# A change to a kernel

A Trainium2 kernel in raw Bass for eight cores. Each change is traced through the code before it is run; then its result is given, and at the end why.

## The kernel

This version passes the check below. Parts that the changes do not touch are left out, as marked.

~~~python
import numpy as np
import concourse.bass as bass
import concourse.mybir as mybir
from concourse.bass_utils import run_bass_kernel_spmd
from contextlib import ExitStack
F32 = mybir.dt.float32
BF16 = mybir.dt.bfloat16
AF = mybir.ActivationFunctionType
ALU = mybir.AluOpType
AX = mybir.AxisListType
P, D, S = 128, 1024, 2048
DC, FC, NSUB = 8, 32, 8
NT, T = 4, 512
NEXP, SLOT, ES = 16, 64, 1024
# ... lines 15 to 18 left out
EBLK = 384
ESLOT = 8
BCOLS = 104
# ... lines 22 to 24 left out
C_EPST, C_EPSS, C_EPS2 = 88, 89, 90
C_SG, C_SB = 91, 99
C_MX, C_NM, C_SM, C_S1, C_RS = 0, 8, 16, 24, 26
C_MXB, C_NMB, C_SMB, C_S1B, C_RSB = 32, 40, 44, 52, 56
FC_NG, FC_NB, FC_SG, FC_SB, FC_SCALE, FC_M1, FC_M2 = 0, 8, 16, 24, 32, 40, 41
H_Z, H_E0, H_R0, H_E1, H_R1 = 12288, 14336, 14848, 15360, 15872
H_QF = (8192, 10240, 6144)
HB_EO, HB_DT, HB_SE, HB_XT, HB_EW = 0, 4096, 8192, 16384, 16384
# ... lines 33 to 41 left out
        for kind in "kvq":
# ... lines 43 to 52 left out
UNITS = [x for i in range(NSUB) for x in layer_units(i)]
AT = {x: u for u, x in enumerate(UNITS)}
NU = len(UNITS)
LAYER = NU // NSUB
UBANK, UBEFORE, AFTER_KVQ = [], [], {}
_in = {}
for _u, _x in enumerate(UNITS):
    _k = _u % LAYER
# ... lines 61 to 67 left out
for _x in UNITS:
    _kind = "o" if _x[0] == "d" else _x[0]
# ... lines 70 to 73 left out
        for j, kind in ((1, "k"), (2, "v"), (0, "q")):
# ... lines 75 to 81 left out
        for tiles in (((2,), (3,)) if i == NSUB - 1 and g == 1 else (both,)):
# ... lines 83 to 85 left out
BLOCKS = [x for i in range(NSUB) for x in layer_blocks(i)]
BLOCK = {x[0]: b for b, x in enumerate(BLOCKS)}
DRAM = [i * NBLK + x[1] for i in range(NSUB) for x in layer_blocks(i)]
DONE = [max(AT[y] for y in x[2]) for x in BLOCKS]
LAST = 2 * NSUB
END_TILES = [(LAST, 0), (LAST, 1), (LAST + 1, 0), (LAST + 1, 1), (LAST, 2), (LAST + 1, 2), (LAST, 3), (LAST + 1, 3)]
END_PAIRS = [(LAST, t, p) for p in range(4) for t in (0, 1)]
END_PAIRS += [(LAST + 1, t, p) for t in (0, 1) for p in range(4)]
END_PAIRS += [(LAST, 2, p) for p in range(4)] + [(LAST, 3, 0), (LAST, 3, 1)]
END_PAIRS += [(LAST + 1, 2, p) for p in range(4)] + [(LAST, 3, 2), (LAST, 3, 3)]
# ... lines 96 to 120 stand in the diff
    return FC if u < NU and UNITS[u][0] == "d" else DC
def later(u, count):
    while count > 0:
        u += 1
        count -= matmuls(u)
    return u
# ... lines 127 to 147 stand in the diff
        _list.sort(key=lambda x: pair_no(*x))
S0 = next(u for u in ROWS if ROWS[u] == (LAST, 0))
S2 = AT[("d", NSUB - 1, 0, 2)]
S3 = AT[("d", NSUB - 1, 0, 3)]
GROUPS = ((0, 1, 2, 3), (4, 5, 6), (7,))
YS = [("y", n, c, t) for n in range(2) for t in range(NT) for c in range(DC)]
# ... lines 154 to 194 left out
    for kind in "ts":
# ... lines 196 to 209 left out
PARTS = list(expert_units())
# ... lines 211 to 217 left out
for _x in PARTS:
    _kind = _x[0]
# ... lines 220 to 223 left out
    elif _kind == "b":
        BANK[_x] = 2 * (_x[1] % 2) + _x[2]
    elif _kind == "y":
        BANK[_x] = _turn % 4
        _turn += 1
    else:
        BANK[_x] = {"g": 4, "u": 5, "t": 6 + _x[-1], "s": 6 + _x[-1], "r": 6 + _x[-1], "c": 6 + _x[1] % 2,
# ... lines 231 to 236 stand in the diff
    ximg = nc.dram_tensor("ximg", [P, DC * S], F32, kind="ExternalInput").ap()
    wblk = nc.dram_tensor("wblk", [NSUB * NBLK, P, 1024], F32, kind="ExternalInput").ap()
    bblob = nc.dram_tensor("bblob", [P, NSUB * BCOLS], F32, kind="ExternalInput").ap()
    ident = nc.dram_tensor("ident", [P, P], F32, kind="ExternalInput").ap()
    seimg = nc.dram_tensor("seimg", [P, DC * ES], F32, kind="ExternalInput").ap()
    ewblk = nc.dram_tensor("ewblk", [EBLK, P, 2048], F32, kind="ExternalInput").ap()
    fcb = nc.dram_tensor("fcb", [P, 48], F32, kind="ExternalInput").ap()
    bgimg = nc.dram_tensor("bgimg", [P, 2560], F32, kind="ExternalInput").ap()
    selimg = nc.dram_tensor("selimg", [P, 1024], F32, kind="ExternalInput").ap()
    ewb = nc.dram_tensor("ewb", [EBLK, P, 2048], BF16).ap()
    seb = nc.dram_tensor("seb", [P, DC * ES], BF16).ap()
    bgb = nc.dram_tensor("bgb", [P, 2560], BF16).ap()
    xsp = nc.dram_tensor("xsp", [P, DC * 1024], F32).ap()
    y = nc.dram_tensor("y", [P, DC * S], F32, kind="ExternalOutput").ap()
    with ExitStack() as st:
        STREAM = st.enter_context(nc.sbuf_tensor("stream", [P, DC * S], F32))
        CONSTS = st.enter_context(nc.sbuf_tensor("consts", [P, 112], F32))
        IDENTB = st.enter_context(nc.sbuf_tensor("identb", [P, P], BF16))
        IDENTF = st.enter_context(nc.sbuf_tensor("identf", [P, P], F32))
        FCONST = st.enter_context(nc.sbuf_tensor("fconst", [P, 48], F32))
        XB = st.enter_context(nc.sbuf_tensor("xb", [P, DC * S], BF16))
        H = st.enter_context(nc.sbuf_tensor("h", [P, DC * S], F32))
        RING = st.enter_context(nc.sbuf_tensor("ring", [P, NSLOT * 1024], BF16))
        YB = st.enter_context(nc.sbuf_tensor("yb", [P, 4 * T], F32))
        SQ = st.enter_context(nc.sbuf_tensor("sq", [P, 4 * T], BF16))
        XP = st.enter_context(nc.sbuf_tensor("xp", [P, 2 * T], BF16))
        R = st.enter_context(nc.sbuf_tensor("rstd", [P, T], F32))
        MR = st.enter_context(nc.sbuf_tensor("mrstd", [P, T], F32))
        BIAS = st.enter_context(nc.sbuf_tensor("bias", [P, NSUB * BCOLS], F32))
        ONES = st.enter_context(nc.sbuf_tensor("ones", [P, P], BF16))
        PB = [st.enter_context(nc.psum_tensor(f"pb{j}", [P, T], F32)) for j in range(8)]
        HBF = H.ap().bitcast(BF16)
        XBF = XB.ap().bitcast(F32)
        SBF = STREAM.ap().bitcast(BF16)
        def sem(name):
            return st.enter_context(nc.semaphore(name))
        def ccol(c):
            return CONSTS[:, c:c + 1]
# ... lines 275 to 285 stand in the diff
        v_one, v_sg, p_u, p_stat = sem("v_one"), sem("v_sg"), sem("p_u"), sem("p_stat")
        a_k, a_q, v_kf, v_v, v_qf = sem("a_k"), sem("a_q"), sem("v_kf"), sem("v_v"), sem("v_qf")
        v_sum, a_z, v_att = sem("v_sum"), sem("a_z"), sem("v_att")
        a_g, v_r, a_sqp, v_xp, a_h = sem("a_g"), sem("v_r"), sem("a_sqp"), sem("v_xp"), sem("a_h")
        a_row, v_row, v_app, a_xb, v_aff = sem("a_row"), sem("v_row"), sem("v_app"), sem("a_xb"), sem("v_aff")
        a_x0, v_x0, a_xn = sem("a_x0"), sem("v_x0"), sem("a_xn")
        p_m, p_blk = sem("p_m"), sem("p_blk")
        v_x, a_x, v_mx, a_e, v_es, v_t, a_t = (sem("v_x"), sem("a_x"), sem("v_mx"), sem("a_e"), sem("v_es"),
                                               sem("v_t"), sem("a_t"))
        v_s, a_s, v_mb, a_f, v_fs, v_c = sem("v_s"), sem("a_s"), sem("v_mb"), sem("a_f"), sem("v_fs"), sem("v_c")
        a_gl, v_gu, v_gt, a_eo, v_y = sem("a_gl"), sem("v_gu"), sem("v_gt"), sem("a_eo"), sem("v_y")
        def bcol(i, c):
            return BIAS[:, i * BCOLS + c:i * BCOLS + c + 1]
        def hcols(c, n=T):
            return H[:, c:c + n]
        def att(c, t):
# ... lines 302 to 313 stand in the diff
            if t == 3:
                return H[:, 0:DC * T].rearrange("p (c s) -> p c s", c=DC)
            return XBF3[:, :, 0:T] if t < 2 else XBF3[:, :, T:2 * T]
        def xb(c, t):
            return XB[:, c * S + t * T: c * S + (t + 1) * T]
        def sums(t, j):
            return XBF3[:, 4 * j:4 * j + 4, t * 256:(t + 1) * 256].rearrange("p (c h) s -> p c h s", h=2)
        def quarters(x):
            return x.rearrange("p c (h s) -> p c h s", h=2)
        def ring(b):
            return RING[:, (b % NSLOT) * 1024:(b % NSLOT + 1) * 1024]
        def ew(b):
            if b < EMOVE:
                return SBF[:, (b % ESLOT) * 4096:(b % ESLOT) * 4096 + 2048]
            return HBF[:, HB_EW + (b % ESLOT) * 2048:HB_EW + (b % ESLOT + 1) * 2048]
        def loaded(b):
            if b < EMOVE:
                return ld_e[b % ESLOT], 16 * (b // ESLOT + 1)
# ... lines 332 to 343 stand in the diff
            return bank.ap().bitcast(BF16)[:, 0:1024]
        def e_slots(eb):
            return RING[:, RB_E + (eb % 2) * 2048:RB_E + (eb % 2 + 1) * 2048]
# ... lines 347 to 395 left out
        def msq_bank(t):
            return PB[4 + 2 * (t % 2)]
        def mean_bank(t):
# ... lines 399 to 415 stand in the diff
            sy.dma_start(out=x0_tile(1), in_=XI3[:, :, T:2 * T]).then_inc(ld_r[1], 16)
            sy.wait_ge(v_x0, 16)
            sy.dma_start(out=xsp.rearrange("p (c s) -> p c s", c=DC), in_=ST3[:, :, 0:2 * T]).then_inc(st_x, 16)
            sy.wait_ge(p_u, AT[("f", NSUB - 1, FC - 1, 3)] + 1)
# ... lines 420 to 433 stand in the diff
                if b == EMOVE:
                    sy.wait_ge(p_m, PART[("s", 7, 1)] + 1)
                if b == EMOVE + ESLOT:
                    sy.wait_ge(p_blk, EMOVE)
                    sy.dma_start(out=ST3[:, :, 0:2 * T],
                                 in_=xsp.rearrange("p (c s) -> p c s", c=DC)).then_inc(ld_rx, 16)
                if b >= ESLOT and not EMOVE <= b < EMOVE + ESLOT:
                    sy.wait_ge(p_blk, b - ESLOT + 1)
                sy.dma_start(out=ew(b), in_=ewb[b]).then_inc(loaded(b)[0], 16)
            Y3 = y.rearrange("p (c s) -> p c s", c=DC)
            for q in range(2):
                for t in range(NT):
                    sy.wait_ge(v_y, 64 + 16 * q + 4 * (t + 1))
                    sy.dma_start(out=Y3[:, 4 * q:4 * q + 4, t * T:(t + 1) * T],
# ... lines 448 to 455 stand in the diff
                gp.dma_start(out=ring(b), in_=wblk[DRAM[b]]).then_inc(ld_w[b % NSLOT], 16)
                for e in range(casts(b), casts(b + 1)):
                    gp.dma_start(out=ewb[e], in_=ewblk[e]).then_inc(ld_c, 16)
# ... lines 459 to 468 stand in the diff
            k = pair_no(n, t, p)
            te.wait_ge(a_sqp, k + 1)
            if p == 0 and tile_no(n, t) >= 2:
                te.wait_ge(v_row, 2 * BANK_TILE[tile_no(n, t)] + 2)
            if p == 0 and n % 2 == 1 and 0 < n < LAST and t < 2:
                for u in AFTER_KVQ[(n - 1) // 2][2 * t:2 * t + 2]:
                    te.wait_ge(emptied[UNITS[u][0]], NTH[UNITS[u]] + 1)
            for j in range(2):
# ... lines 477 to 488 stand in the diff
                    te.wait_ge(ld_w[b % NSLOT], 16 * (b // NSLOT + 1))
                return ring(b)
            for u in range(NU):
# ... lines 492 to 496 left out
                if kind in "kvq" and 18 <= u % LAYER < 26 and UBANK[u] in (4, 6):
                    te.wait_ge(v_row, 2 * tile_no(2 * i, 2 if UBANK[u] == 4 else 3) + 2)
                if kind in "kvq":
# ... lines 500 to 502 left out
                    for dc in range(DC):
                        last = mm(te, bank, w[:, dc * P:(dc + 1) * P], xb(dc, t), dc == 0, dc == DC - 1)
                    last.then_inc(p_u, 1)
                elif kind == "o":
# ... lines 507 to 518 left out
                    else:
                        if t == 2 and c == 0:
                            te.wait_ge(v_att, 16 * i + 16)
                        for hc in range(DC):
                            last = mm(te, bank, w[:, hc * P:(hc + 1) * P], att(hc, t), hc == 0, hc == DC - 1)
                        last.then_inc(p_u, 1)
                elif kind == "f":
# ... lines 526 to 528 left out
                    for dc in range(DC):
                        last = mm(te, bank, w[:, dc * P:(dc + 1) * P], xb(dc, t), dc == 0, dc == DC - 1)
                    last.then_inc(p_u, 1)
                else:
                    for q in range(4):
                        alone = i == NSUB - 1 and t >= 2
                        w = block((kind, i, t if alone else t - t % 2, c, q), alone or t % 2 == 0)
                        for j in range(8):
# ... lines 537 to 540 left out
                                te.wait_ge(a_h, NTH[("f", i, FC - 1, t)] + 1)
                            last = mm(te, bank, w[:, j * P:(j + 1) * P], h1(fc, t), fc == 0, fc == FC - 1)
# ... lines 543 to 548 stand in the diff
                    pe_stats(te, LAST + 1, 1, (u - S0 - 41) // 2)
                if u == S3 + 5:
                    for p in range(4):
                        pe_stats(te, LAST + 1, 2, p)
            pe_stats(te, LAST, 3, 3)
        def pe_experts(te):
# ... lines 555 to 564 left out
            for x in PARTS:
# ... lines 566 to 639 left out
                elif kind == "w":
                    _, p, dh, hf = x
                    te.wait_ge(v_gt, 2 * p + hf + 1)
                    for q in (2 * hf, 2 * hf + 1):
# ... lines 644 to 646 left out
                        for k in range(4):
                            for e in range(2):
                                o = (4 * q + k) * P + e * SLOT
                                last = mm(te, bank[e * SLOT:(e + 1) * SLOT, 0:T], YBB[:, o:o + SLOT],
# ... lines 651 to 653 left out
                    if hf == 1:
                        last = mm(te, bank[:, 0:T], pair_rows(dh, p), BDT[64 * dh:64 * dh + 48, :], False, True)
                else:
# ... lines 657 to 660 left out
                    for p in GROUPS[n]:
                        last = mm(te, bank[:, 0:T], HBF[:, HB_EO + p * D + c * P: HB_EO + p * D + (c + 1) * P],
                                  XB[:, p * S + t * T: p * S + (t + 1) * T], p == GROUPS[n][0], p == GROUPS[n][-1])
                if x in PART:
                    last.then_inc(p_m, 1)
        def act_squares(ac, n, t, p):
            k = pair_no(n, t, p)
            if n == LAST + 1:
# ... lines 669 to 683 stand in the diff
            elif k >= 2:
                ac.wait_ge(p_stat, k - 1)
# ... lines 686 to 694 stand in the diff
            ac.wait_ge(v_row, 2 * r + 1)
# ... lines 696 to 716 stand in the diff
                ac.activation(XB3[:, c:c + 1, t * T:(t + 1) * T], src, AF.Identity, bias=bcol(i, b + c),
                              scale=bcol(i, s + c)).then_inc(a_xb, 1)
        def act_x0(ac, t, c):
# ... lines 720 to 722 left out
            ac.activation(x, x, AF.Identity, bias=bcol(NSUB - 1, B_L2B + c)).then_inc(a_x0, 1)
        def act_xn(ac, t, c):
# ... lines 725 to 728 left out
            ac.activation(halves(XB3[:, c:c + 1, t * T:(t + 1) * T]), tmp[:, c % 4:c % 4 + 1], AF.Identity,
                          bias=FCONST[:, FC_NB + c:FC_NB + c + 1],
                          scale=FCONST[:, FC_NG + c:FC_NG + c + 1]).then_inc(a_xn, 1)
# ... lines 732 to 747 left out
        def act_z(ac, i, c, hf):
# ... lines 749 to 753 left out
                ac.wait_ge(v_att, k - 1)
            ac.activation(z, hcols(H_QF[c % 3] + 1024 * hf, 1024), AF.Ln, bias=ccol(C_EPSS),
# ... lines 756 to 779 stand in the diff
                kind, i, c, t = x
                bank = PB[UBANK[u]][:, 0:T]
                if kind == "k":
# ... lines 783 to 786 left out
                    ac.activation(hcols(H_R1), bank, AF.Relu, bias=bcol(i, B_BK + c)).then_inc(a_k, 1)
# ... lines 788 to 797 left out
                elif kind == "f":
                    ac.wait_ge(p_u, u + 1)
                    ac.activation(h1(c, t), bank, AF.Gelu_apprx_tanh, bias=bcol(i, B_B1 + c)).then_inc(a_h, 1)
                elif kind in "od":
                    n, b = (2 * i + 1, B_BO) if kind == "o" else (2 * i + 2, B_B2)
                    k = residual_no(n, t, c // 2)
                    ac.wait_ge(p_u, u + 1)
                    if u == S2:
# ... lines 806 to 814 stand in the diff
                    if n < LAST:
                        act_xb(ac, n, t, j)
                if u - 1 in ROWS:
# ... lines 818 to 823 stand in the diff
                if u == S3:
                    act_mean2(ac, LAST, 2)
                    act_rstd(ac, LAST, 2)
# ... lines 827 to 894 left out
        def dve_xp(ve, n, t, p):
            k = pair_no(n, t, p)
            if n == LAST + 1:
                ve.wait_ge(v_x0, 8 * t + 2 * p + 2)
            if (n, t) == (LAST + 1, 2):
                ve.wait_ge(v_x0, 24)
            elif k >= 2:
                ve.wait_ge(p_stat, k - 1)
            ve.tensor_tensor(xp_sum(n, t, p), tile_of(n, t, 2 * p, 2 * p + 1),
                             tile_of(n, t, 2 * p + 1, 2 * p + 2), ALU.add).then_inc(v_xp, 1)
        def dve_sum(ve, n, t, p):
            if p == 1:
                ve.tensor_tensor(sums(t, 0), quarters(xpair(t, 0)), quarters(xpair(t, 1)), ALU.add).then_inc(v_xs, 1)
            elif p > 1:
                ve.wait_ge(v_xs, xs_no(n, t, p - 1) + 1)
                ve.tensor_tensor(sums(t, 0), sums(t, 0), quarters(xpair(t, p)), ALU.add).then_inc(v_xs, 1)
        def dve_add(ve, n, t, p):
            if p == 0:
# ... lines 913 to 921 stand in the diff
                ve.wait_ge(p_stat, 4 * tile_no(n, t))
                ve.tensor_tensor(XP[:, T:2 * T].rearrange("p (h s) -> p h s", h=2), sums(t, 1)[:, 0], sums(t, 1)[:, 1],
                                 ALU.add)
                ve.tensor_tensor(XP[:, 0:T].rearrange("p (h s) -> p h s", h=2), sums(t, 0)[:, 0], sums(t, 0)[:, 1],
                                 ALU.add).then_inc(v_xp, 4)
        def dve_var(ve, n, t):
            ve.wait_ge(a_row, 3 * tile_no(n, t) + 1)
            ve.tensor_tensor(R[:], msq_bank(t)[:, 0:T], R[:], ALU.subtract).then_inc(v_row, 1)
        def dve_mr(ve, n, t):
            ve.wait_ge(a_row, 3 * tile_no(n, t) + 3)
            ve.tensor_tensor(MR[:], mean_bank(t)[:, 0:T], R[:], ALU.mult).then_inc(v_row, 1)
        def dve_apply(ve, n, t, j):
            r = tile_no(n, t)
            x = tile_of(n, t, 4 * (j // 2), 4 * (j // 2) + 4)
            out, rs, mrs = x, R[:].unsqueeze(1).broadcast_to([P, 4, T]), MR[:].unsqueeze(1).broadcast_to([P, 4, T])
            if (n, t) == (LAST + 1, 2):
                out, x = TMP3, halves(x)
                rs = R[:].rearrange("p (h s) -> p h s", h=2).unsqueeze(1).broadcast_to([P, 4, 2, T // 2])
                mrs = MR[:].rearrange("p (h s) -> p h s", h=2).unsqueeze(1).broadcast_to([P, 4, 2, T // 2])
            elif n == LAST + 1:
                out = YB3
            if j % 2 == 0:
                if n == LAST + 1:
                    if t < 2:
                        ve.wait_ge(v_r, 248)
                    elif t == 3:
                        ve.wait_ge(v_r, 256)
                    if (t, j) != (0, 0):
                        ve.wait_ge(a_xn, 8 * t + 2 * j)
                ve.tensor_tensor(out, x, rs, ALU.mult).then_inc(v_app, 1)
            else:
                ve.wait_ge(v_row, 2 * r + 2)
                ve.wait_ge(v_app, 4 * r + j)
                ve.tensor_tensor(out, out, mrs, ALU.subtract).then_inc(v_app, 1)
# ... lines 956 to 982 left out
        def dve_att(ve, i, c, hf):
            k = 16 * i + 2 * c + hf
            if c == 6 and hf == 0:
                ve.wait_ge(v_att, 16 * i + 12)
            ve.wait_ge(a_z, 2 * k + 2)
# ... lines 988 to 998 stand in the diff
            ve.tensor_scalar(CONSTS[:, C_SB:C_SB + 8], FCONST[:, FC_SB:FC_SB + 8], FCONST[:, FC_SCALE:FC_SCALE + 1],
# ... lines 1000 to 1028 stand in the diff
                kind, i, c, t = x
                bank = PB[UBANK[u]][:, 0:T]
                if kind == "k":
                    ve.wait_ge(a_k, NTH[x] + 1)
                    ve.scalar_tensor_tensor(hcols(H_E1), hcols(H_E1), 1.0, hcols(H_R1), ALU.min, ALU.add,
                                            accum_out=ccol(C_SK + 4 * c + t)).then_inc(v_kf, 1)
# ... lines 1035 to 1059 left out
                elif kind in "od" and c % 2 == 1:
# ... lines 1061 to 1063 left out
                    if p == 0:
                        if n == 1:
                            ve.wait_ge(a_xb, 8 * tile_no(0, t) + 8)
                        else:
# ... lines 1068 to 1077 stand in the diff
                    if u - 2 - 2 * j in ROWS:
                        n, t = ROWS[u - 2 - 2 * j]
                        dve_apply(ve, n, t, j)
                if u - 1 in ROWS:
                    dve_mr(ve, *ROWS[u - 1])
                if u in ROWS:
                    dve_var(ve, *ROWS[u])
# ... lines 1085 to 1092 stand in the diff
                    dve_mr(ve, LAST, 2)
                    dve_apply(ve, LAST, 2, 0)
                    dve_apply(ve, LAST, 2, 1)
                if u == S3 + 1:
                    dve_apply(ve, LAST, 2, 2)
# ... lines 1098 to 1110 left out
        def dve_experts(ve):
# ... lines 1112 to 1123 left out
            def scale_slots(eb):
                ve.wait_ge(a_e, 4 * eb + 4)
                ve.reduce_sum(ccol(C_S1 + eb % 2), CONSTS[:, C_SM + 4 * (eb % 2):C_SM + 4 * (eb % 2) + 4],
                              axis=AX.X).then_inc(v_es, 1)
                ve.wait_ge(v_es, 3 * eb + 1)
                ve.reciprocal(ccol(C_RS + eb % 2), ccol(C_S1 + eb % 2)).then_inc(v_es, 1)
                ve.wait_ge(v_es, 3 * eb + 2)
                ve.tensor_scalar(e_slots(eb), e_slots(eb), ccol(C_RS + eb % 2), None, ALU.mult).then_inc(v_es, 1)
            def scale_tokens(k):
                ve.wait_ge(a_f, 2 * k + 2)
                ve.reduce_sum(ccol(C_S1B + k % 4), CONSTS[:, C_SMB + 2 * (k % 4):C_SMB + 2 * (k % 4) + 2],
                              axis=AX.X).then_inc(v_fs, 1)
                ve.wait_ge(v_fs, 3 * k + 1)
# ... lines 1137 to 1142 stand in the diff
                    ve.wait_ge(p_m, m + 1)
                    o = HB_XT + x[1] * D
                    ve.tensor_copy(HBF[:, o:o + D], eight(bank)).then_inc(v_x, 1)
                elif kind == "a":
# ... lines 1147 to 1150 left out
                    ve.reduce_max(ccol(C_MX + 4 * (eb % 2) + t), bank[:, 0:T], axis=AX.X).then_inc(v_mx, 1)
                    if t == 3:
                        ve.wait_ge(v_mx, 5 * eb + 4)
# ... lines 1154 to 1160 stand in the diff
                    ve.wait_ge(p_m, m + 1)
                    ve.tensor_copy(slots(x[1], 0), four(bank)).then_inc(v_s, 1)
                elif kind == "b":
# ... lines 1164 to 1167 left out
                    ve.reduce_max(ccol(C_MXB + 2 * (k % 4) + h), bank[:, 0:T], axis=AX.X).then_inc(v_mb, 1)
                    if h == 1:
                        ve.wait_ge(v_mb, 3 * k + 2)
                        ve.reduce_max(ccol(C_NMB + k % 4), CONSTS[:, C_MXB + 2 * (k % 4):C_MXB + 2 * (k % 4) + 2],
# ... lines 1172 to 1178 stand in the diff
                elif kind == "u":
                    n = 4 * x[1] + x[2]
                    ve.wait_ge(p_m, m + 1)
                    ve.wait_ge(a_gl, n + 1)
                    if n >= 4:
# ... lines 1184 to 1189 stand in the diff
                    ve.tensor_copy(YBB[:, h * 1024:(h + 1) * 1024], eight(bank)).then_inc(v_gt, 1)
                elif kind == "y":
                    _, n, c, t = x
                    ve.wait_ge(p_m, m + 1)
                    xo = ST3[:, c, t * T:(t + 1) * T]
# ... lines 1195 to 1198 left out
                    ve.tensor_tensor(xo, xo, bank[:, 0:T], ALU.add).then_inc(v_y, 1)
# ... lines 1200 to 1301 left out
~~~

## The check

Each version is built for the chip and then run in the instruction-level simulator with its race detector on. The run must end, and the outputs must be finite and agree with the reference within bounds. A version can fail by a data race, a semaphore race, a deadlock, NaN or inf, wrong values, a read of memory that it has not written, or a refusal by the build. The simulator fills memory that was never written with NaN and refuses most reads of bytes that still belong to an earlier tile. The race detector takes semaphore waits and drains, with what follows from them, as order. Queue order serves between TensorE's matmuls and transposes, except in the row-tile case below; on another engine it does not order a compute instruction's write after an earlier compute instruction's read, whatever the distance. It also counts as data races, when nothing orders them, two engines on one PSUM bank and 32-partition quadrant, reads included; two matmuls from different row tiles of one tiling mode into one bank and quadrant; and two Pool instructions in which different Q7 cores both read or both write the same 16 partitions, the cores being counted from each operand's start partition. A wait on an engine's compute instruction covers its earlier compute instructions. Most reads of SBUF or PSUM bytes last written under another tensor's name are refused, padding included.

## Change 1, to the kernel above

~~~diff
--- before.py
+++ after.py
@@ -96,25 +96,27 @@
 END_PAIRS += [(LAST + 1, 3, p) for p in range(4)]
 def tile_no(n, t):
     if n >= LAST:
-        return 4 * LAST + 2 + END_TILES.index((n, t))
-    return 4 * n + t + (4 if n < 0 else 2)
+        return 4 * LAST + END_TILES.index((n, t))
+    return 4 * n + t
 def pair_no(n, t, p):
     if n >= LAST:
-        return 16 * LAST + 8 + END_PAIRS.index((n, t, p))
+        return 16 * LAST + END_PAIRS.index((n, t, p))
     if n > 0 and n % 2 == 0:
         return 4 * tile_no(n, t - t % 2) + 2 * p + t % 2
     return 4 * tile_no(n, t) + p
 def residual_no(n, t, p):
     if n == LAST:
         return 16 * (n - 1) + (2 * p + t if t < 2 else 4 * t + p)
-    return pair_no(n, t, p) - 24
-BANK_TILE = {r: r - 2 for r in range(2, 4 * LAST + 6)}
-BANK_TILE.update({4 * LAST + 6: 4 * LAST + 4, 4 * LAST + 7: 4 * LAST + 6, 4 * LAST + 8: 4 * LAST + 5,
-                  4 * LAST + 9: 4 * LAST + 8})
-def summed(n):
-    return 0 < n < 2 * NSUB and n % 2 == 0
+    return pair_no(n, t, p) - 16
+BANK_TILE = {r: r - 2 for r in range(2, 4 * LAST + 4)}
+BANK_TILE.update({4 * LAST + 4: 4 * LAST + 2, 4 * LAST + 5: 4 * LAST + 4, 4 * LAST + 6: 4 * LAST + 3,
+                  4 * LAST + 7: 4 * LAST + 6})
+def summed(n, t):
+    return 0 < n < 2 * NSUB and (n % 2 == 0 or t >= 2)
 def add_no(n, t, p):
-    return 12 * (n // 2 - 1) + 6 * (t // 2) + 2 * (p - 1) + t % 2
+    if n % 2:
+        return 18 * (n // 2) + 3 * (t - 2) + p - 1
+    return 18 * (n // 2 - 1) + 6 + 6 * (t // 2) + 2 * (p - 1) + t % 2
 def xs_no(n, t, p):
     return add_no(n, t, p)
 def matmuls(u):
@@ -127,21 +129,34 @@
 SQUARES, STATS = {}, {}
 ADDS = {}
 ROWS = {}
+SUMS = {}
+for _t in (2, 3):
+    _k = 0 if _t == 2 else 8
+    for _p in range(4):
+        SQUARES.setdefault(_k + _p // 2, []).append((0, _t, _p))
+        SUMS.setdefault(_k + _p // 2, []).append((0, _t, _p))
+        STATS.setdefault(_k + 1 + _p // 2, []).append((0, _t, _p))
+    ROWS[_k + 3] = (0, _t)
+SIDE = {AT[("f", _i, 0, 2)] + 26: _i for _i in range(7)}
+BIAS_PIECES = ((0, 1024), (1024, 2048), (2048, 2560))
 _prev = -100
 for _n in range(1, LAST + 1):
     _kind, _i = ("o", (_n - 1) // 2) if _n % 2 else ("d", _n // 2 - 1)
     for _t in range(NT):
         for _p in range(4):
             _end = AT[(_kind, _i, 2 * _p + 1, _t)]
-            SQUARES.setdefault(_end + (_kind == "o"), []).append((_n, _t, _p))
-            if summed(_n):
+            if _kind == "o" and _t >= 2:
+                _end = AT[("f", _i, 0, 0)] + 10 * _t - 18 + 2 * _p
+            SQUARES.setdefault(_end + (_kind == "o" and _t < 2), []).append((_n, _t, _p))
+            if summed(_n, _t):
                 ADDS.setdefault(_end + 1, []).append((_n, _t, _p))
                 if _p == 3:
                     STATS.setdefault(later(_end + 1, 24), []).append((_n, _t, _p))
+                    _sums = later(_end + 1, 24)
             else:
                 STATS.setdefault(later(_end, 24), []).append((_n, _t, _p))
         if _n < LAST or _t < 2:
-            _prev = max(_prev + 8, later(AT[(_kind, _i, 7, _t)] + summed(_n), 24))
+            _prev = max(_prev + 8, _sums if summed(_n, _t) else later(AT[(_kind, _i, 7, _t)], 24))
             ROWS[_prev] = (_n, _t)
 for _table in (SQUARES, STATS, ADDS):
     for _list in _table.values():
@@ -231,6 +246,18 @@
                     "w": 6 + _x[2] if _kind == "w" else 0}[_kind]
     BEFORE[_x] = [] if _kind == "w" and _x[3] == 1 else [_in[BANK[_x]]]
     _in[BANK[_x]] = _x
+SCALES = {}
+_todo = []
+for _x in PARTS:
+    if _x[0] in "ab" and _x[2] == (3 if _x[0] == "a" else 1):
+        _todo.append(_x[:2])
+    elif _x[0] == "u":
+        SCALES[_x], _todo = _todo, []
+    elif _x[0] == "c" or _x[0] == "t" and _x[2] == 0:
+        _y = ("b" if _x[0] == "c" else "a", _x[1])
+        if _y in _todo:
+            SCALES[_x] = [_y]
+            _todo.remove(_y)
 YNO = {_x: k for k, _x in enumerate(x for x in PARTS if x[0] == "y")}
 def build_nc():
     nc = bass.Bass("TRN2", target_bir_lowering=False)
@@ -275,11 +302,12 @@
         ST3 = STREAM.ap().rearrange("p (c s) -> p c s", c=DC)
         def mm(te, out, w, x, start, stop):
             return te.matmul(out, w, x, start=start, stop=stop, skip_group_check=True)
-        ld_se, ld_b, ld_id, ld_fc, st_se = sem("ld_se"), sem("ld_b"), sem("ld_id"), sem("ld_fc"), sem("st_se")
+        ld_sq, ld_b, ld_id, ld_fc, st_se = sem("ld_sq"), sem("ld_b"), sem("ld_id"), sem("ld_fc"), sem("st_se")
         ld_x = [sem(f"ld_x{t}") for t in range(NT)]
         ld_w = [sem(f"ld_w{j}") for j in range(NSLOT)]
         ld_r = [sem(f"ld_r{t}") for t in range(NT)]
-        ld_c, ld_s2, ld_bg, ld_bd, st_y = sem("ld_c"), sem("ld_s2"), sem("ld_bg"), sem("ld_bd"), sem("st_y")
+        ld_c, ld_s2, ld_bd, st_y = sem("ld_c"), sem("ld_s2"), sem("ld_bd"), sem("st_y")
+        v_se, a_se, p_se = sem("v_se"), sem("a_se"), sem("p_se")
         st_bg, ld_sel, st_x, ld_rx = sem("st_bg"), sem("ld_sel"), sem("st_x"), sem("ld_rx")
         ld_e = [sem(f"ld_e{j}") for j in range(2 * ESLOT)]
         v_id, v_tab, v_xs, v_ss = sem("v_id"), sem("v_tab"), sem("v_xs"), sem("v_ss")
@@ -302,12 +330,11 @@
             return HBF[:, c * S + t * T: c * S + (t + 1) * T]
         def h1(fc, t):
             return HBF[:, fc * 1024 + (t % 2) * T: fc * 1024 + (t % 2) * T + T]
-        H3 = H[:, 0:DC * ES].rearrange("p (c s) -> p c s", c=DC)
         XBF3 = XBF.rearrange("p (c s) -> p c s", c=DC)
         XB3 = XB.ap().rearrange("p (c s) -> p c s", c=DC)
         YB3 = YB.ap().rearrange("p (c s) -> p c s", c=4)
         def tile_of(n, t, lo, hi):
-            return (H3 if n < 0 else ST3)[:, lo:hi, t * T:(t + 1) * T]
+            return ST3[:, lo:hi, t * T:(t + 1) * T]
         def xpair(t, p):
             return tile_of(0, t, 2 * p, 2 * p + 2)
         def x0_tile(t):
@@ -332,12 +359,17 @@
             return ld_e[ESLOT + b % ESLOT], 16 * ((b - EMOVE) // ESLOT + 1)
         def two(buf, j):
             return buf[:, j * 2 * T:(j + 1) * 2 * T].rearrange("p (c s) -> p c s", c=2)
-        FIRST = [(-1, 0), (-1, 1)] + [(0, t) for t in range(NT)]
+        SE3 = YB.ap().rearrange("p (c s) -> p c s", c=DC)
+        SEQ3 = SQ.ap().rearrange("p (c s) -> p c s", c=DC)
+        SEX3 = XP.ap().rearrange("p (c s) -> p c s", c=4)
+        SEI3 = seimg.rearrange("p (c s) -> p c s", c=DC)
+        SEB3 = seb.rearrange("p (c s) -> p c s", c=DC)
+        Q = T // 2
         YBB = YB.ap().bitcast(BF16)
         BGT = YBB[:, 2048:4096]
         BDT = BIAS.ap().bitcast(BF16)[:, 0:T]
         SEL = XP
-        TAB, RAW, REST = XB[:, 0:2560], XBF[:, 2048:4608], XBF[:, 4608:7168]
+        RAW, TAB = YB[:, 0:1024], YBB[:, 2048:3072]
         def half_bf(bank, k):
             return bank.ap().bitcast(BF16)[:, k * P:(k + 1) * P]
         def eight(bank):
@@ -399,17 +431,24 @@
             return PB[5 + 2 * (t % 2)]
         XI3 = ximg.rearrange("p (c s) -> p c s", c=DC)
         def sync(sy):
+            for t in range(2):
+                sy.dma_start(out=ST3[:, :, t * T:(t + 1) * T], in_=XI3[:, :, t * T:(t + 1) * T]).then_inc(ld_x[t], 16)
+            sy.dma_start(out=BIAS[:], in_=bblob).then_inc(ld_b, 16)
+            for t in range(2, NT):
+                sy.dma_start(out=ST3[:, :, t * T:(t + 1) * T], in_=XI3[:, :, t * T:(t + 1) * T]).then_inc(ld_x[t], 16)
             sy.dma_start(out=FCONST[:], in_=fcb).then_inc(ld_fc, 16)
             sy.dma_start(out=IDENTF[:], in_=ident).then_inc(ld_id, 16)
-            sy.dma_start(out=RAW, in_=bgimg).then_inc(ld_bg, 16)
-            sy.dma_start(out=H[:, 0:DC * ES], in_=seimg).then_inc(ld_se, 16)
-            for t in range(NT):
-                sy.dma_start(out=ST3[:, :, t * T:(t + 1) * T], in_=XI3[:, :, t * T:(t + 1) * T]).then_inc(ld_x[t], 16)
-            sy.dma_start(out=BIAS[:], in_=bblob).then_inc(ld_b, 16)
-            sy.wait_ge(v_tab, 4)
-            sy.dma_start(out=bgb, in_=TAB).then_inc(st_bg, 16)
-            sy.wait_ge(a_xb, 16)
-            sy.dma_start(out=seb, in_=HBF[:, 16384:16384 + DC * ES]).then_inc(st_se, 16)
+            for i in range(7):
+                sy.wait_ge(v_r, residual_no(2 * i + 2, 1, 3) + 1)
+                if i < 4:
+                    sy.dma_start(out=SE3, in_=SEI3[:, :, i * Q:(i + 1) * Q]).then_inc(ld_sq, 16)
+                    sy.wait_ge(a_se, 11 * (i + 1))
+                    sy.dma_start(out=SEB3[:, :, i * Q:(i + 1) * Q], in_=SEQ3).then_inc(st_se, 16)
+                else:
+                    lo, hi = BIAS_PIECES[i - 4]
+                    sy.dma_start(out=RAW[:, 0:hi - lo], in_=bgimg[:, lo:hi]).then_inc(ld_sq, 16)
+                    sy.wait_ge(v_tab, 4 * (i - 3))
+                    sy.dma_start(out=bgb[:, lo:hi], in_=TAB[:, 0:hi - lo]).then_inc(st_bg, 16)
             sy.wait_ge(p_u, AT[("f", NSUB - 1, FC - 1, 1)] + 1)
             sy.dma_start(out=x0_tile(0), in_=XI3[:, :, 0:T]).then_inc(ld_r[0], 16)
             sy.wait_ge(v_x0, 8)
@@ -420,14 +459,14 @@
             sy.dma_start(out=x0_tile(2), in_=XI3[:, :, 2 * T:3 * T]).then_inc(ld_r[2], 16)
             sy.wait_ge(p_u, NU)
             sy.dma_start(out=x0_tile(3), in_=XI3[:, :, 3 * T:4 * T]).then_inc(ld_r[3], 16)
-            sy.wait_ge(st_se, 16)
+            sy.wait_ge(st_se, 64)
             sy.dma_start(out=HBF[:, HB_SE:HB_SE + DC * ES], in_=seb).then_inc(ld_s2, 16)
             sy.wait_ge(st_x, 16)
             sy.wait_ge(v_app, 4 * tile_no(LAST + 1, 1) + 4)
             sy.wait_ge(ld_c, 16 * EBLK)
             for b in range(EBLK):
                 if b == ESLOT:
-                    sy.wait_ge(st_bg, 16)
+                    sy.wait_ge(st_bg, 48)
                     sy.wait_ge(a_xn, 32)
                     sy.dma_start(out=BGT, in_=bgb[:, 0:2048]).then_inc(ld_bd, 16)
                     sy.dma_start(out=BDT, in_=bgb[:, 2048:2560]).then_inc(ld_bd, 16)
@@ -448,8 +487,10 @@
                                  in_=ST3[:, 4 * q:4 * q + 4, t * T:(t + 1) * T]).then_inc(st_y, 16)
             sy.wait_ge(st_y, 16 * 2 * NT)
         def casts(b):
-            return min(EBLK, b * EBLK // BLOCK[("f", NSUB - 1, 0, 0)])
+            lo, hi = BLOCK[("o", 0, 0)], BLOCK[("f", NSUB - 1, 0, 0)]
+            return min(EBLK, max(0, b - lo) * EBLK // (hi - lo))
         def gpsimd(gp):
+            gp.wait_ge(ld_x[1], 16)
             for b in range(len(BLOCKS)):
                 if b >= NSLOT:
                     gp.wait_ge(p_u, DONE[b - NSLOT] + 1)
@@ -459,10 +500,12 @@
             gp.wait_ge(a_xn, 32)
             gp.dma_start(out=SEL[:], in_=selimg).then_inc(ld_sel, 16)
         def pe_stats(te, n, t, p):
-            if summed(n):
+            if summed(n, t):
                 r = tile_no(n, t)
                 te.wait_ge(v_xp, 4 * r + 4)
                 te.wait_ge(v_row, 2 * BANK_TILE[r] + 2)
+                if n % 2 == 0 and n <= 8 and t == 2:
+                    te.wait_ge(v_se, 5 * (n // 2) - 2)
                 mm(te, msq_bank(t)[:, 0:T], ONES[:], XP[:, T:2 * T], True, True)
                 mm(te, mean_bank(t)[:, 0:T], ONES[:], XP[:, 0:T], True, True).then_inc(p_stat, 4)
                 return
@@ -477,12 +520,21 @@
                 mm(te, msq_bank(t)[:, 0:T], ONES[:], sq_pair(n, t, p)[:, j, :], p == 0 and j == 0, p == 3 and j == 1)
             te.wait_ge(v_xp, k + 1)
             mm(te, mean_bank(t)[:, 0:T], ONES[:], xp_sum(n, t, p)[:, 0, :], p == 0, p == 3).then_inc(p_stat, 1)
+        def pe_side(te, i):
+            if i < 4:
+                te.wait_ge(v_row, 2 * tile_no(2 * i + 2, 0) + 2)
+                te.wait_ge(a_se, 11 * i + 1)
+                for c in range(DC):
+                    mm(te, msq_bank(0)[:, 0:Q], ONES[:], SEQ3[:, c, :], c == 0, c == DC - 1)
+                te.wait_ge(v_se, 5 * i + 1)
+                for c in range(4):
+                    last = mm(te, mean_bank(0)[:, 0:Q], ONES[:], SEX3[:, c, :], c == 0, c == 3)
+                last.then_inc(p_se, 1)
         def pe_layers(te):
             te.wait_ge(v_one, 1)
-            for n, tiles in ((-1, 2), (0, NT)):
-                for t in range(tiles):
-                    for p in range(4):
-                        pe_stats(te, n, t, p)
+            for t in range(2):
+                for p in range(4):
+                    pe_stats(te, 0, t, p)
             def block(key, first):
                 b = BLOCK[key]
                 if first:
@@ -543,6 +595,8 @@
                     last.then_inc(p_u, 1)
                 for n, t, p in STATS.get(u, ()):
                     pe_stats(te, n, t, p)
+                if u - 3 in SIDE:
+                    pe_side(te, SIDE[u - 3])
                 if u - S0 in (25, 27, 29, 31):
                     pe_stats(te, LAST + 1, 0, (u - S0 - 25) // 2)
                 if u - S0 in (41, 43, 45, 47):
@@ -669,15 +723,17 @@
                 ac.wait_ge(v_x0, 8 * t + 2 * p + 2)
             elif n > 0:
                 ac.wait_ge(v_r, residual_no(n, t, p) + 1)
-            if summed(n):
+            if summed(n, t):
                 if p == 0:
                     ac.activation(sums(t, 1), quarters(tile_of(n, t, 0, 2)), AF.Square).then_inc(a_sqp, 1)
                     return
-                if p == 1:
-                    ac.wait_ge(p_stat, 4 * tile_no(n, 0))
+                if p == 1 and t == 2 and n % 2 == 0 and n <= 8:
+                    ac.wait_ge(st_se, 16 * (n // 2))
+                if p == 1 and t == 2 * (n % 2):
+                    ac.wait_ge(p_stat, 4 * tile_no(n, 2 * (n % 2)))
                 if add_no(n, t, p) >= 2:
                     ac.wait_ge(v_ss, add_no(n, t, p) - 1)
-                ac.activation(two(SQ, t % 2), tile_of(n, t, 2 * p, 2 * p + 2), AF.Square).then_inc(a_sqp, 1)
+                ac.activation(two(SQ, add_no(n, t, p) % 2), tile_of(n, t, 2 * p, 2 * p + 2), AF.Square).then_inc(a_sqp, 1)
                 return
             if (n, t) == (LAST + 1, 2):
                 ac.wait_ge(v_x0, 24)
@@ -686,9 +742,11 @@
             ac.activation(sq_pair(n, t, p), tile_of(n, t, 2 * p, 2 * p + 2), AF.Square).then_inc(a_sqp, 1)
         def act_mean2(ac, n, t):
             r = tile_no(n, t)
-            ac.wait_ge(p_stat, 4 * r + 4 if summed(n) else pair_no(n, t, 3) + 1)
+            ac.wait_ge(p_stat, 4 * r + 4 if summed(n, t) else pair_no(n, t, 3) + 1)
             if r > 0:
                 ac.wait_ge(v_app, 4 * r)
+            if n % 2 == 0 and 0 < n <= 8 and t == 2:
+                ac.wait_ge(v_se, 5 * (n // 2))
             ac.activation(R[:], mean_bank(t)[:, 0:T], AF.Square).then_inc(a_row, 1)
         def act_rstd(ac, n, t):
             r = tile_no(n, t)
@@ -696,21 +754,13 @@
             if n == LAST + 1:
                 ac.activation(R[:], R[:], AF.Ln, bias=ccol(C_EPS2), scale=1.0 + EPS_TOP).then_inc(a_row, 1)
             else:
-                ac.activation(R[:], R[:], AF.Ln, bias=ccol(C_EPST if n <= 0 else C_EPSS)).then_inc(a_row, 1)
+                ac.activation(R[:], R[:], AF.Ln, bias=ccol(C_EPST if n == 0 else C_EPSS)).then_inc(a_row, 1)
             ac.wait_ge(a_row, 3 * r + 2)
             ac.activation(R[:], R[:], AF.Exp, scale=-0.5).then_inc(a_row, 1)
         def act_xb(ac, n, t, c):
             ac.wait_ge(v_app, 4 * tile_no(n, t) + 2 * (c // 4) + 2)
             src = tile_of(n, t, c, c + 1)
-            if n < 0:
-                o = 16384 + c * ES + t * T
-                if c == 0 and t == 0:
-                    ac.wait_ge(v_sg, 2)
-                ac.activation(HBF[:, o:o + T].unsqueeze(1), src, AF.Identity, bias=ccol(C_SB + c),
-                              scale=ccol(C_SG + c)).then_inc(a_xb, 1)
-            elif n == 0:
-                if c == 0 and t == 0:
-                    ac.wait_ge(st_bg, 16)
+            if n == 0:
                 ac.activation(XB3[:, c:c + 1, t * T:(t + 1) * T], src, AF.Identity).then_inc(a_xb, 1)
             else:
                 i, s, b = (n - 1) // 2, B_L1S if n % 2 else B_L2S, B_L1B if n % 2 else B_L2B
@@ -756,24 +806,42 @@
                           scale=ccol(C_SUMK + c)).then_inc(a_z, 1)
             ac.wait_ge(a_z, 2 * k + 1)
             ac.activation(z, z, AF.Exp, scale=-1.0).then_inc(a_z, 1)
+        def act_side(ac, i, d):
+            a = 11 * i
+            if i >= 4:
+                return
+            if d == 0:
+                ac.wait_ge(ld_sq, 16 * (i + 1))
+                ac.wait_ge(p_stat, 4 * tile_no(2 * i + 2, 1) + 4)
+                ac.activation(SEQ3, SE3, AF.Square).then_inc(a_se, 1)
+            if d == 5:
+                ac.wait_ge(p_se, i + 1)
+                ac.wait_ge(v_app, 4 * tile_no(2 * i + 2, 1) + 4)
+                ac.activation(R[:, 0:Q], mean_bank(0)[:, 0:Q], AF.Square).then_inc(a_se, 1)
+            if d == 6:
+                ac.wait_ge(v_se, 5 * i + 2)
+                ac.activation(R[:, 0:Q], R[:, 0:Q], AF.Ln, bias=ccol(C_EPST))
+                ac.activation(R[:, 0:Q], R[:, 0:Q], AF.Exp, scale=-0.5).then_inc(a_se, 1)
+            if 10 <= d < 14:
+                if d == 10:
+                    ac.wait_ge(v_sg, 2)
+                    ac.wait_ge(v_se, 5 * i + 5)
+                for c in (2 * d - 20, 2 * d - 19):
+                    ac.activation(SEQ3[:, c, :], SE3[:, c, :], AF.Identity, bias=ccol(C_SB + c),
+                                  scale=ccol(C_SG + c)).then_inc(a_se, 1)
         def act_layers(ac):
             ac.wait_ge(v_one, 1)
-            ac.wait_ge(ld_se, 16)
-            for p in range(4):
-                act_squares(ac, -1, 0, p)
-            for k, (n, t) in enumerate(FIRST):
-                if k + 1 < len(FIRST):
-                    n2, t2 = FIRST[k + 1]
-                    if n2 == 0:
-                        ac.wait_ge(ld_x[t2], 16)
-                    for p in range(4):
-                        act_squares(ac, n2, t2, p)
-                act_mean2(ac, n, t)
-                act_rstd(ac, n, t)
-                if (n, t) == (-1, 0):
-                    ac.wait_ge(ld_fc, 16)
-                for c in range(DC):
-                    act_xb(ac, n, t, c)
+            for t in range(2):
+                ac.wait_ge(ld_x[t], 16)
+                for p in range(4):
+                    act_squares(ac, 0, t, p)
+                if t == 1:
+                    for c in range(DC):
+                        act_xb(ac, 0, 0, c)
+                act_mean2(ac, 0, t)
+                act_rstd(ac, 0, t)
+            for c in range(DC):
+                act_xb(ac, 0, 1, c)
             ac.wait_ge(ld_b, 16)
             for u in range(NU):
                 x = UNITS[u]
@@ -806,9 +874,13 @@
                         ac.wait_ge(a_xn, 16)
                     if k >= 2:
                         ac.wait_ge(v_r, k - 1)
+                    if kind == "d" and c == 0 and t == 2 and 4 <= i < 7:
+                        ac.wait_ge(st_bg, 16 * (i - 3))
                     ac.activation(YB[:, ((k % 2) * 2 + c % 2) * T:((k % 2) * 2 + c % 2 + 1) * T], bank,
                                   AF.Gelu_apprx_tanh, bias=bcol(i, b + c)).then_inc(a_g, 1)
                 for n, t, p in SQUARES.get(u, ()):
+                    if n == 0:
+                        ac.wait_ge(ld_x[t], 16)
                     act_squares(ac, n, t, p)
                 for j in range(DC):
                     n, t = ROWS.get(u - 5 - j, (LAST, 0))
@@ -818,6 +890,9 @@
                     act_rstd(ac, *ROWS[u - 1])
                 if u in ROWS:
                     act_mean2(ac, *ROWS[u])
+                for d in (0, 5, 6, 10, 11, 12, 13):
+                    if u - d in SIDE:
+                        act_side(ac, SIDE[u - d], d)
                 act_last(ac, u - S0)
                 if 0 <= u - S2 < 8:
                     act_x0(ac, 2, u - S2)
@@ -913,9 +988,11 @@
                 return
             k = add_no(n, t, p)
             ve.wait_ge(a_sqp, pair_no(n, t, p) + 1)
-            if k >= 2:
+            if n % 2 and p > 1:
+                ve.wait_ge(v_ss, k)
+            elif k >= 2:
                 ve.wait_ge(v_ss, k - 1)
-            ve.tensor_tensor(sums(t, 1), sums(t, 1), quarters(two(SQ, t % 2)), ALU.add).then_inc(v_ss, 1)
+            ve.tensor_tensor(sums(t, 1), sums(t, 1), quarters(two(SQ, k % 2)), ALU.add).then_inc(v_ss, 1)
             if p == 3:
                 ve.wait_ge(v_xs, xs_no(n, t, 3) + 1)
                 ve.wait_ge(v_ss, k + 1)
@@ -988,11 +1065,48 @@
             ve.scalar_tensor_tensor(HBF[:, c * S + hf * 1024: c * S + hf * 1024 + 1024],
                                     hcols(H_QF[c % 3] + 1024 * hf, 1024), ccol(C_KV + c),
                                     hcols(H_Z + 1024 * hf, 1024), ALU.mult, ALU.mult).then_inc(v_att, 1)
+        def dve_side(ve, i, d):
+            if d == 0:
+                ve.wait_ge(ld_sq, 16 * (i + 1))
+            if i >= 4:
+                if d == 0:
+                    m, (lo, hi) = 4 * (i - 4), BIAS_PIECES[i - 4]
+                    raw, tab = RAW[:, 0:hi - lo], TAB[:, 0:hi - lo]
+                    ve.tensor_copy(tab, raw).then_inc(v_tab, 1)
+                    ve.wait_ge(v_tab, m + 1)
+                    ve.scalar_tensor_tensor(raw, tab, FCONST[:, FC_M1:FC_M1 + 1], raw, ALU.mult, ALU.add).then_inc(v_tab, 1)
+                    ve.wait_ge(v_tab, m + 2)
+                    ve.tensor_copy(tab, raw).then_inc(v_tab, 1)
+                    ve.wait_ge(v_tab, m + 3)
+                    ve.scalar_tensor_tensor(tab, tab, FCONST[:, FC_M2:FC_M2 + 1], raw, ALU.mult, ALU.add).then_inc(v_tab, 1)
+                return
+            if d == 0:
+                ve.wait_ge(p_stat, 4 * tile_no(2 * i + 2, 1) + 4)
+                pairs = SE3.rearrange("p (c h) s -> p c h s", h=2)
+                ve.tensor_tensor(SEX3, pairs[:, :, 0], pairs[:, :, 1], ALU.add).then_inc(v_se, 1)
+            if d == 5:
+                ve.wait_ge(a_se, 11 * i + 2)
+                ve.tensor_tensor(R[:, 0:Q], msq_bank(0)[:, 0:Q], R[:, 0:Q], ALU.subtract).then_inc(v_se, 1)
+            if d == 6:
+                ve.wait_ge(a_se, 11 * i + 3)
+                ve.tensor_tensor(MR[:, 0:Q], mean_bank(0)[:, 0:Q], R[:, 0:Q], ALU.mult).then_inc(v_se, 1)
+            if d == 8:
+                ve.tensor_tensor(SE3, SE3, R[:, 0:Q].unsqueeze(1).broadcast_to([P, DC, Q]), ALU.mult).then_inc(v_se, 1)
+                ve.wait_ge(v_se, 5 * i + 4)
+                ve.tensor_tensor(SE3, SE3, MR[:, 0:Q].unsqueeze(1).broadcast_to([P, DC, Q]), ALU.subtract).then_inc(v_se, 1)
         def dve_layers(ve):
             ve.memset(ccol(C_EPST), EPS_TOP)
             ve.memset(ccol(C_EPSS), EPS_SUB)
             ve.memset(ccol(C_EPS2), EPS_TOP * EPS_TOP)
             ve.memset(ONES[:], 1.0 / D).then_inc(v_one, 1)
+            for t in range(2):
+                ve.wait_ge(ld_x[t], 16)
+                for p in range(4):
+                    dve_xp(ve, 0, t, p)
+                dve_var(ve, 0, t)
+                dve_mr(ve, 0, t)
+                for j in range(4):
+                    dve_apply(ve, 0, t, j)
             ve.wait_ge(ld_fc, 16)
             ve.tensor_scalar(CONSTS[:, C_SG:C_SG + 8], FCONST[:, FC_SG:FC_SG + 8], FCONST[:, FC_SCALE:FC_SCALE + 1],
                              None, ALU.mult).then_inc(v_sg, 1)
@@ -1000,29 +1114,6 @@
                              None, ALU.mult).then_inc(v_sg, 1)
             ve.wait_ge(ld_id, 16)
             ve.tensor_copy(IDENTB[:], IDENTF[:]).then_inc(v_id, 1)
-            ve.wait_ge(ld_bg, 16)
-            ve.tensor_copy(TAB, RAW).then_inc(v_tab, 1)
-            ve.wait_ge(v_tab, 1)
-            ve.scalar_tensor_tensor(REST, TAB, FCONST[:, FC_M1:FC_M1 + 1], RAW, ALU.mult, ALU.add).then_inc(v_tab, 1)
-            ve.wait_ge(v_tab, 2)
-            ve.tensor_copy(TAB, REST).then_inc(v_tab, 1)
-            ve.wait_ge(v_tab, 3)
-            ve.scalar_tensor_tensor(TAB, TAB, FCONST[:, FC_M2:FC_M2 + 1], REST, ALU.mult, ALU.add).then_inc(v_tab, 1)
-            ve.wait_ge(ld_se, 16)
-            for p in range(4):
-                dve_xp(ve, -1, 0, p)
-            for k, (n, t) in enumerate(FIRST):
-                if k + 1 < len(FIRST):
-                    n2, t2 = FIRST[k + 1]
-                    if n2 == 0:
-                        ve.wait_ge(ld_x[t2], 16)
-                    for p in range(4):
-                        dve_xp(ve, n2, t2, p)
-                dve_var(ve, n, t)
-                dve_mr(ve, n, t)
-                for j in range(4):
-                    dve_apply(ve, n, t, j)
-            ve.wait_ge(st_se, 16)
             ve.wait_ge(ld_b, 16)
             for u in range(NU):
                 x = UNITS[u]
@@ -1068,10 +1159,13 @@
                             ve.wait_ge(v_aff, 32 * (n - 2) + 8 * t + 8)
                     ve.tensor_tensor(xpair(t, p), xpair(t, p), two(YB, k % 2), ALU.add).then_inc(v_r, 1)
                     ve.wait_ge(v_r, k + 1)
-                    if summed(n):
+                    if summed(n, t):
                         dve_sum(ve, n, t, p)
                     else:
                         dve_xp(ve, n, t, p)
+                for n, t, p in SUMS.get(u, ()):
+                    ve.wait_ge(ld_x[t], 16)
+                    dve_xp(ve, n, t, p)
                 for n, t, p in ADDS.get(u, ()):
                     dve_add(ve, n, t, p)
                 for j in range(4):
@@ -1085,8 +1179,11 @@
                 for c in range(DC):
                     if u - 24 - c in ROWS:
                         n, t = ROWS[u - 24 - c]
-                        if n < LAST:
+                        if 0 < n < LAST:
                             dve_affine(ve, n, t, c)
+                for d in (0, 5, 6, 8):
+                    if u - d in SIDE:
+                        dve_side(ve, SIDE[u - d], d)
                 dve_last(ve, u - S0)
                 if u == S3:
                     dve_var(ve, LAST, 2)
@@ -1137,6 +1234,12 @@
                 ve.reciprocal(ccol(C_RSB + k % 4), ccol(C_S1B + k % 4)).then_inc(v_fs, 1)
                 ve.wait_ge(v_fs, 3 * k + 2)
                 ve.tensor_scalar(e_tokens(k), e_tokens(k), ccol(C_RSB + k % 4), None, ALU.mult).then_inc(v_fs, 1)
+            def scales(x):
+                for kind, k in SCALES.get(x, ()):
+                    if kind == "a":
+                        scale_slots(k)
+                    else:
+                        scale_tokens(k)
             for x in PARTS:
                 m, kind, bank = PART.get(x), x[0], PB[BANK[x]]
                 if kind == "x" and x[1] in (12, 14):
@@ -1154,7 +1257,7 @@
                         ve.reduce_max(ccol(C_NM + eb % 2), CONSTS[:, C_MX + 4 * (eb % 2):C_MX + 4 * (eb % 2) + 4],
                                       axis=AX.X, negate=True).then_inc(v_mx, 1)
                 elif kind == "t" and x[2] == 0:
-                    scale_slots(x[1])
+                    scales(x)
                     ve.wait_ge(p_m, m + 1)
                     ve.tensor_copy(dispatch(x[1], 0), eight(bank)).then_inc(v_t, 1)
                 elif kind == "s" and x[2] == 0:
@@ -1172,7 +1275,7 @@
                                       axis=AX.X, negate=True).then_inc(v_mb, 1)
                 elif kind == "c":
                     k = x[1]
-                    scale_tokens(k)
+                    scales(x)
                     ve.wait_ge(p_m, m + 1)
                     ve.tensor_copy(XB3[:, :, k * P:(k + 1) * P],
                                    eight(bank).rearrange("p (e s) -> p e s", e=8)).then_inc(v_c, 1)
@@ -1184,6 +1287,7 @@
                         ve.wait_ge(p_m, PART[("r", x[1] - 1, x[2] // 2)] + 1)
                     ve.tensor_tensor(SQ[:, x[2] * T:(x[2] + 1) * T], (MR if n % 2 else R)[:], bank[:, 0:T],
                                      ALU.mult).then_inc(v_gu, 1)
+                    scales(x)
                 elif kind == "r":
                     _, p, h = x
                     ve.wait_ge(p_m, m + 1)
~~~

### Trace

1. Hunks in order.
   - Numbering: the tiles with n < 0 vanish, so `tile_no`, `pair_no`, `residual_no` and `BANK_TILE` shift. `summed(n, t)` now includes odd n with t >= 2, and `add_no` uses 18 per layer pair.
   - Schedule: `SUMS`, `SIDE`, `BIAS_PIECES`, and new `SQUARES`/`STATS`/`ROWS` entries for (0,2) and (0,3).
   - `SCALES` moves the softmax scaling in the expert part.
   - Semaphores: `ld_se` and `ld_bg` are dropped; `ld_sq`, `v_se`, `a_se` and `p_se` are added.
   - Views: `SE3` on YB, `SEQ3` on SQ, `SEX3` on XP, and `RAW`/`TAB` on YB.
   - `sync`: loads reordered, plus a loop of seven side pieces. gpsimd waits on `ld_x[1]`, and `casts` starts later.
   - PE: `pe_side` on `msq_bank(0)` (PB[4]) and `mean_bank(0)` (PB[5]).
   - ACT: `act_side`, a new prologue, and new waits on `st_se`, `v_se` and `st_bg`.
   - DVE: `dve_side`, a new prologue, `SUMS` and `scales`.

2. Numbering.
   - (0,0) gives tile 0 and pair 0. (1,0,0) gives pair 16 and residual 0. (16,·) gives residual base 240.
   - `add_no`: n=1 spans 3*(0..1)+0..2 = 0..5. n=2 gives 6 + 6*(t//2) + 2*(p-1) + t%2 = 6..17. n=3 starts at 18.
   - The sequence is contiguous, so `two(SQ, k % 2)` alternates on both ACT and DVE.
   - `BANK_TILE` keys drop by two throughout and their values too.

3. Prologue.
   - ACT squares tile 0, then for t=0 runs mean2 and rstd, and afterwards squares tile 1. In between it issues `act_xb(ac, 0, 0, c)`, which waits `v_app` of 2 or 4.
   - DVE reaches those applies after `dve_var` (`a_row` 1), `dve_mr` (`a_row` 3) and `v_row` 2. Its chain does not need tile 1's squares.
   - For t=1, `act_mean2` waits `v_app` 4 before rewriting R. No cycle appears here.
   - `C_EPST` is written ahead of `v_one`, on which ACT waits. The `v_sg` scales are written after both tiles and read only at d == 10 under `ac.wait_ge(v_sg, 2)`.

4. Removed waits.
   - `st_bg` and `st_se` before XB and H reuse go with their old buffers, because the raw tables no longer sit in XB nor the slots in H.
   - The later reads of `seb` and `bgb` need all pieces, and `sync` waits `st_se` 64 (four stores) and `st_bg` 48 (three stores). Both counts match.

5. Side piece counts.
   - ACT for piece i: d=0 one increment, d=5 one, d=6 one, d=10..13 eight. The total is 11, matching `11 * (i + 1)`.
   - DVE: d=0, 5 and 6 give three and d=8 gives two, five in all. For i=0, Square R waits `p_se` 1, the subtract waits `a_se` 2, Ln waits `v_se` 2, and MR waits `a_se` 3.
   - The affine waits `v_se` 5. The DMA sees `a_se` 11.

6. Does the YB reuse race? `SE3` is loaded after `v_r` for (2i+2,1,3), whose add was the last reader of YB. The affine at d=13 reads `SE3` on ACT, and the later `d` gelu writes YB on ACT, which queue order alone does not protect. However, later f units on ACT increment `a_h`, PE waits for `NTH[("f", i, FC - 1, t)] + 1` among the d matmuls, and the gelu follows `ac.wait_ge(p_u, u + 1)`. That path covers the read, provided those f units follow unit SIDE+13; the order of `layer_units` is left out, but the index +26 within a 32-unit-or-longer run makes it plausible.

7. Does SQ or XP reuse race? The Square into `SEQ3` and the add into `SEX3` both wait `p_stat` for tile (2i+2,1). The next summed write of SQ at t=2, p=1 waits `st_se` 16*(n//2), and n=2i+2 makes that i+1 stores. PE reads of `SEQ3` precede the affine through `p_se`. These close.

8. Banks PB[4] and PB[5] during a piece: PE waits `v_row` of tile (2i+2,0), whose contents were the last read from them. Tile (2i+2,2) waits `v_se` 5*(i+1)-2 = 5i+3 in `pe_stats`, which comes after the `msq_bank` read (5i+2) and the `mean_bank` read (5i+3). The ACT mean read precedes through the `a_se` chain. Closed.

9. R and MR: `act_side` d=5 waits `v_app` for tile (2i+2,1). The next `act_mean2` waits `v_se` 5*(n//2), the end of the slot apply. Closed between pieces. Inside the piece, d=6 reads
   `ac.activation(R[:, 0:Q], R[:, 0:Q], AF.Ln, bias=ccol(C_EPST))`
   `ac.activation(R[:, 0:Q], R[:, 0:Q], AF.Exp, scale=-0.5).then_inc(a_se, 1)`.
   Is Exp's read of R[:, 0:256] ordered after Ln's write?

10. Ln carries no `then_inc`, and no wait or drain stands between the two calls. The only wait, `ac.wait_ge(v_se, 5 * i + 2)`, precedes Ln and concerns the DVE subtract. Exp reads the very bytes Ln writes, and overwrites bytes Ln reads. The full-tile form in `act_rstd` puts `ac.wait_ge(a_row, 3 * r + 2)` exactly there.

11. Does ACT queue order serve instead? The Trainium skill's VectorE page says the pipeline drain does not make a same-engine read-after-write safe, and reports a ScalarE accumulator output read stale by the next instruction. The stated check accepts queue order only between TensorE instructions; a write after an earlier read on another engine is explicitly unordered. Exp's in-place write after Ln's in-place read is therefore unordered too. The count of 11 leaves no spare increment that could order the pair.

12. Is the pair reached? `SIDE` maps `AT[("f", i, 0, 2)] + 26` for i = 0..6 and `act_side` runs d=6 for i < 4. Every value 26+6 lies inside the layer loop, so it runs four times, first in layer 0. The `dve_side` chain does wait at 5i+4 between its two in-place SE3 steps, and the table steps wait at m+1, m+2 and m+3, so those do not share the defect.

13. Remaining places.
   - Odd-n adds wait `v_ss` k for p > 1, which orders the in-place sums.
   - `scales` moves work to later `u` or `t`/`c` steps. The positions in `PARTS` are left out, but each pending entry is forced before its own `t` or `c`.
   - Seven `sync` pieces wait in layer order, and PE needs only `v_row`/`a_se`/`v_se` from the same layer. No cycle is seen.
   - New operands are SBUF or single-PSUM inputs on legal engines.

14. Weighing: the unordered Ln and Exp on R is present on every schedule and is met in layer 0. Nothing printed fails before it. The expected result is a data race on R[:, 0:256] between two ScalarE instructions.

Verdict before the run: it fails with a data race (chance of passing: 5 in 100).

### Result

The version failed with a data race.

~~~text
RaceCondition: Single-core race (core 0)
READ(rstd) without proper synchronization with prior op WRITE(rstd) which is Activation instruction #458, but this READ is only synchronized with Activation instructions through #456.
Prior Instruction I-39016 : ACT Activation out=[dt.float32@rstd_set:[[512, 128], [1, 256]]] in=[dt.float32@rstd_set:[[512, 128], [1, 256]], dt.float32@consts_set+88:[[112, 128], [1, 1]], 1, 0] func=ActivationFunctionType.Ln 
Current Instruction I-39017 : ACT Activation out=[dt.float32@rstd_set:[[512, 128], [1, 256]]] in=[dt.float32@rstd_set:[[512, 128], [1, 256]], 0, -0.5, 0] func=ActivationFunctionType.Exp  update:S[a_se]++1
~~~

## Trying a fix

Steps 9 and 10 found this fault. WRITE(rstd), Activation #458, is the `AF.Ln` call of `act_side`; I-39017, the `AF.Exp`, is ordered only through #456. The repair tried here gives Ln an `a_se` increment, makes Exp wait for it, and recounts each piece from 11 to 12.

~~~diff
--- before.py
+++ after.py
@@ -443,5 +443,5 @@
                 if i < 4:
                     sy.dma_start(out=SE3, in_=SEI3[:, :, i * Q:(i + 1) * Q]).then_inc(ld_sq, 16)
-                    sy.wait_ge(a_se, 11 * (i + 1))
+                    sy.wait_ge(a_se, 12 * (i + 1))
                     sy.dma_start(out=SEB3[:, :, i * Q:(i + 1) * Q], in_=SEQ3).then_inc(st_se, 16)
                 else:
@@ -524,5 +524,5 @@
             if i < 4:
                 te.wait_ge(v_row, 2 * tile_no(2 * i + 2, 0) + 2)
-                te.wait_ge(a_se, 11 * i + 1)
+                te.wait_ge(a_se, 12 * i + 1)
                 for c in range(DC):
                     mm(te, msq_bank(0)[:, 0:Q], ONES[:], SEQ3[:, c, :], c == 0, c == DC - 1)
@@ -808,5 +808,5 @@
             ac.activation(z, z, AF.Exp, scale=-1.0).then_inc(a_z, 1)
         def act_side(ac, i, d):
-            a = 11 * i
+            a = 12 * i
             if i >= 4:
                 return
@@ -821,5 +821,6 @@
             if d == 6:
                 ac.wait_ge(v_se, 5 * i + 2)
-                ac.activation(R[:, 0:Q], R[:, 0:Q], AF.Ln, bias=ccol(C_EPST))
+                ac.activation(R[:, 0:Q], R[:, 0:Q], AF.Ln, bias=ccol(C_EPST)).then_inc(a_se, 1)
+                ac.wait_ge(a_se, a + 3)
                 ac.activation(R[:, 0:Q], R[:, 0:Q], AF.Exp, scale=-0.5).then_inc(a_se, 1)
             if 10 <= d < 14:
@@ -1086,8 +1087,8 @@
                 ve.tensor_tensor(SEX3, pairs[:, :, 0], pairs[:, :, 1], ALU.add).then_inc(v_se, 1)
             if d == 5:
-                ve.wait_ge(a_se, 11 * i + 2)
+                ve.wait_ge(a_se, 12 * i + 2)
                 ve.tensor_tensor(R[:, 0:Q], msq_bank(0)[:, 0:Q], R[:, 0:Q], ALU.subtract).then_inc(v_se, 1)
             if d == 6:
-                ve.wait_ge(a_se, 11 * i + 3)
+                ve.wait_ge(a_se, 12 * i + 4)
                 ve.tensor_tensor(MR[:, 0:Q], mean_bank(0)[:, 0:Q], R[:, 0:Q], ALU.mult).then_inc(v_se, 1)
             if d == 8:
~~~

Exp now waits for Ln's completion at 12i+3, and the MR product waits for Exp at 12i+4. Eight affines bring a piece to 12, which `sync` awaits. The new wait depends only on the preceding ScalarE call, so it adds no cycle. The main risk is a second fault that the first one hid, in the reuse of YB, SQ and XP or in the moved expert scales, whose surrounding lines are partly left out. The printed chains there appear closed, so a pass is likely. Chance of passing: 84 in 100.

The patched version passed the check.

The run confirms that the order between `Ln` and `Exp` and the recount to 12 satisfy the check; the patched version was not run on a chip. The patch cures the fault, since `Exp` now starts after `Ln` has completed. It adds one increment and one wait between those two calls, in each of four pieces. The pass also shows that the check finds no second fault behind the first; the printed side code shows no other such pair.

## Why change 1 failed

The check decides the case: queue order counts only between TensorE instructions, so a ScalarE read of what ScalarE just wrote needs a wait or a drain, or an order that follows from one. `act_rstd` runs the same `Ln` and `Exp` on `R` with `ac.wait_ge(a_row, 3 * r + 2)` between them; `act_side` copied the two calls without an increment and a wait. This run does not settle what a chip would do with the pair. The Trainium skill's ScalarE page says that back-to-back ACTIVATEs overlap by about 93 ns, and its VectorE page says that AWS's compiler treats a same-engine read-after-write as needing a semaphore, so the order is not one to leave out.

The trace in hindsight. Step 10 decided it: `Ln` "carries no `then_inc`, and no wait or drain stands between the two calls". At least three steps are inexact, and none of these bears on the verdict. Step 2 says that the `BANK_TILE` keys drop by two throughout, but the range still starts at 2 with the value `r - 2`; its end and the four listed entries drop. Step 3's "In between" misplaces `act_xb(ac, 0, 0, c)`: the code issues it after tile 1's squares and before tile 1's `act_mean2`. Step 3 also has the slot scales read only at `d == 10`; the wait stands there, but the affines read them at `d` 10 to 13. Step 13 says that `scales` moves work to later steps; compared with the old code, the scaling runs at its own `t` or `c` as before, or earlier, at a `u` that comes before it.

The counts in steps 5 and 12 hold: 1 + 1 + 1 + 8 = 11 increments of `a_se`, five of `v_se`, and four runs of `d == 6`. Step 11's second ground, the write after `Ln`'s read, follows from the check's text; the message names only the read.

Step 6 rested on a guess about unit order ("plausible"), as `layer_units` is left out, and step 13 on positions in `PARTS`. The patched version's pass shows that the check raises nothing there.

To carry over. When a chain of dependent instructions is copied into new code on an engine other than TensorE, check that each one which reads or overwrites what the one before it wrote is ordered after it by a wait, a drain or what follows from them. Where an increment is added for this, recount every wait on that semaphore.
